# A change to a kernel

A Trainium2 kernel in raw Bass. Each change is traced through the code before it is run; then its result is given, and at the end why.

## The inputs

From the reference program:

~~~python
kernel_name = 'mk_macaron_d2_jaxref_r8_1704b8'
~~~

The reference program's inputs, by name, type and shape:

~~~text
L0_attn_x: float32 [4, 1024, 128]
L0_attn_w_qkv: float32 [128, 3072]
L0_attn_w_out: float32 [1024, 128]
L0_attn_ln_g: float32 [128]
L0_attn_ln_b: float32 [128]
L0_attn_mem_beta: float32 [1, 16, 1, 1]
L0_ffn_gate_w: float32 [8, 128]
L0_ffn_gate_b: float32 [8]
L0_ffn_w1: float32 [8, 256, 128]
L0_ffn_b1: float32 [8, 256]
L0_ffn_w3: float32 [8, 256, 128]
L0_ffn_b3: float32 [8, 256]
L0_ffn_w2: float32 [8, 128, 128]
L0_ffn_b2: float32 [8, 128]
L0_ffn_sw1: float32 [256, 128]
L0_ffn_sb1: float32 [256]
L0_ffn_sw3: float32 [256, 128]
L0_ffn_sb3: float32 [256]
L0_ffn_sw2: float32 [128, 128]
L0_ffn_sb2: float32 [128]
L1_attn_Wq: float32 [128, 128]
L1_attn_bq: float32 [128]
L1_attn_Wk: float32 [128, 128]
L1_attn_bk: float32 [128]
L1_attn_Wv: float32 [128, 128]
L1_attn_bv: float32 [128]
L1_attn_Wo: float32 [128, 128]
L1_attn_bo: float32 [128]
L1_attn_Wproj: float32 [128, 128]
L1_attn_bproj: float32 [128]
L1_attn_W1: float32 [64, 128]
L1_attn_b1: float32 [64]
L1_attn_W2: float32 [1, 64]
L1_attn_b2: float32 [1]
L1_ffn_Wr1: float32 [128, 32]
L1_ffn_br1: float32 [32]
L1_ffn_Wr2: float32 [32, 8]
L1_ffn_br2: float32 [8]
L1_ffn_Ws1: float32 [128, 512]
L1_ffn_bs1: float32 [512]
L1_ffn_Ws2: float32 [512, 128]
L1_ffn_bs2: float32 [128]
L1_ffn_We1: float32 [8, 128, 512]
L1_ffn_be1: float32 [8, 512]
L1_ffn_We2: float32 [8, 512, 128]
L1_ffn_be2: float32 [8, 128]
~~~

## The kernel

This version passes the check below. Parts that the changes do not touch are left out, as marked.

~~~python
from collections import namedtuple
from contextlib import ExitStack
import math
import numpy as np
import concourse.bass as bass
from concourse import mybir
F32 = mybir.dt.float32
F32R = mybir.dt.float32r
U32 = mybir.dt.uint32
I32 = mybir.dt.int32
ALU = mybir.AluOpType
ACT = mybir.ActivationFunctionType
AX = mybir.AxisListType
P = 128
BATCH, SEQ, D = 4, 1024, 128
SEG = 32
TILES = SEQ // SEG
GROUP = 4
TRIPS = TILES // GROUP
BLOCK = GROUP * P
HEADS, DH = 16, 64
PAIRS = HEADS // 2
INNER = HEADS * DH
E = 8
NE = E + 1
LN_EPS = 1e-5
def at(trip, per_trip, n):
    return trip * per_trip + n
def wait(eng, sem, value):
    if not isinstance(value, int) or value > 0:
        eng.wait_ge(sem, value)
def wait_alone(eng, sem, value, passed):
    if not isinstance(value, int) or value > 0:
        eng.wait_ge(sem, value)
        eng.sem_inc(passed, 1)
class Named:
    pass
def stage_sems(nc, ctx, prefix, names, **lists):
    make = lambda n: nc.alloc_semaphore(name=f"{prefix}_{n}")
    single = [make(n) for n in names.split()]
    several = [[make(f"{n}{k}") for k in range(count)] for n, count in lists.items()]
    def give_back():
        nc.clear_and_free_semaphores(single + [sem for sems in several for sem in sems])
        nc.all_engine_barrier()
    ctx.callback(give_back)
    return namedtuple(prefix, names.split() + list(lists))(*single, *several)
# ... lines 47 to 80 left out
    d.before = sb("d_before", [P, P])
# ... lines 82 to 129 left out
class Dispatch:
# ... lines 131 to 183 left out
    def pe_logits(self, pe, j):
# ... lines 185 to 187 left out
        for t in range(GROUP):
            last = nc.tensor.matmul(r.ps_l[:, t * E:(t + 1) * E], r.hidden[:, t * P:(t + 1) * P], self.w.router2[:, :], start=(t == 0), stop=True,
                                    skip_group_check=True)
# ... lines 191 to 359 left out
    def pe_starts(self, pe):
# ... lines 361 to 363 left out
        nc.tensor.matmul(r.ps_l[0:E, 64:64 + TABLE], d.before[0:E, 0:E], r.tile_count[:, 0:1].broadcast_to([E, TABLE]), start=True, stop=True,
                         skip_group_check=True).then_inc(s.start_ps, 1)
# ... lines 366 to 385 left out
    def pe_tables(self, pe):
# ... lines 387 to 389 left out
        nc.tensor.matmul(r.ps_l[0:1, 192:192 + TABLE], d.ones[0:E, 0:1], r.row_of[:, :], start=True, stop=True,
                         skip_group_check=True).then_inc(s.table_ps, 1)
# ... lines 392 to 426 left out
    r.part = sb("part", [P, 2, GROUP, E])
# ... lines 428 to 431 left out
    r.ps_l = ps("route_ps_l")
# ... lines 433 to 443 left out
class GatedDispatch(Dispatch):
# ... lines 445 to 457 left out
    def pe_logits(self, pe, j):
# ... lines 459 to 461 left out
        for t in range(GROUP):
            last = nc.tensor.matmul(r.ps_l[:, t * E:(t + 1) * E], r.xnT[j % 2][:, t * P:(t + 1) * P], self.w.router[:, :], start=(t == 0), stop=True,
                                    skip_group_check=True)
# ... lines 465 to 473 left out
    def dve_top2(self, dve, j):
# ... lines 475 to 490 left out
        wait_alone(dve, s.gate_step, k(6), s.passed)
# ... lines 492 to 500 left out
    def dve_pair(self, dve, j):
        nc, r, s = self.nc, self.r, self.s
        tiles = slice(j * GROUP, (j + 1) * GROUP)
        nc.vector.scalar_tensor_tensor(out=r.part[:, :, :, :], in0=r.score[:, :, :].unsqueeze(1).broadcast_to([P, 2, GROUP, E]), scalar=0.5, in1=r.hot[:, :, :, :],
                                       op0=ALU.mult, op1=ALU.mult).then_inc(s.gate_step, 1)
        dve.wait_ge(s.gate_step, at(j, GATED_STEPS, 9))
        nc.vector.tensor_reduce(r.xn[:, :, tiles, D + 1], r.part[:, :, :, :], AX.X, ALU.add).then_inc(s.weights_ready, 1)
# ... lines 508 to 513 stand in the diff
    with ExitStack() as ctx:
        sb = lambda name, shape, dt=F32: ctx.enter_context(nc.sbuf_tensor(f"g{call}_{name}", shape, dt))
# ... lines 516 to 519 left out
        r.ps_pos = ps_y[1]
        ps_t = [r.ps_x, r.ps_l]
        up = sb("up", [P, NE, 2, 2, 2, F], F32R)
# ... lines 523 to 539 left out
        block = ctx.enter_context(nc.Block())
# ... lines 541 to 559 left out
        def _(pool):
            pool_row_numbers(nc, r, s)
            dispatch.pool_rstd(pool, 0, 1, 0)
            dispatch.pool_rstd(pool, 1, 2, 1)
            dispatch.pool_rstd(pool, 2, 4, 2)
            dispatch.pool_bias(pool)
            pool.wait_ge(s.set_up, 4)
            for j in range(TRIPS):
                dispatch.pool_scatter(pool, j)
                if j == 1:
                    dispatch.pool_rstd(pool, 4, 8, 3)
            for i in range(MAX_TILES):
                dispatch.pool_tile_back(pool, i, K.pairs, x_tile, y_tile)
        @block.tensor
        def _(pe):
            def above(j, half):
                pe.wait_ge(s.x_high, j + 1)
                pe.wait_ge(s.x_low, j + 1)
                for k in (2 * half, 2 * half + 1):
                    _, m, part = PARTS[k]
# ... lines 580 to 582 left out
                    nc.tensor.matmul(ps_h[k][:, :], up[:, E, 0, m, part, :], x_lo[j % X_BLOCKS][:, :], start=False, stop=True).then_inc(s.h_full[k], 1)
            def below(j):
# ... lines 585 to 587 left out
                nc.tensor.matmul(ps_y[0][:, :], d.ones_r[:, :], r.down_bias[:, E, :].unsqueeze(1).broadcast_to([P, GROUP, D]), start=True, stop=False,
                                 skip_group_check=True)
                pe.wait_ge(s.a_ready, j + 1)
                for t in range(GROUP):
# ... lines 592 to 597 stand in the diff
                pe.wait_ge(s.bias_ready, 1)
            def turn_tile(i):
# ... lines 600 to 637 left out
            for j in range(TRIPS):
# ... lines 639 to 642 left out
                if j + 2 < TRIPS:
                    dispatch.pe_logits(pe, j + 2)
# ... lines 645 to 650 stand in the diff
                if j + 2 == TRIPS:
                    dispatch.pe_totals(pe)
# ... lines 653 to 656 left out
            for k, (_, m, part) in enumerate(PARTS):
                last = nc.tensor.matmul(r.ps_x[:, k * TABLE:(k + 1) * TABLE], natural[m][:, :, part], r.mine_tile[:, :], start=True, stop=True, skip_group_check=True)
# ... lines 659 to 741 left out
        def _(dve):
# ... lines 743 to 874 left out
            if not kept:
# ... lines 876 to 881 stand in the diff
        sb = lambda name, shape, dt=F32: ctx.enter_context(nc.sbuf_tensor(f"s{call}_{name}", shape, dt))
# ... lines 883 to 886 left out
        r.ps_pos = ps_y[1]
        ps_t = [r.ps_x, r.ps_l]
# ... lines 889 to 891 left out
        up = sb("up", [P, NE, 2, 512], F32R)
# ... lines 893 to 902 left out
        block = ctx.enter_context(nc.Block())
# ... lines 904 to 926 left out
        def _(pool):
            pool_row_numbers(nc, r, s)
            dispatch.pool_rstd(pool, 0, 1, 0)
            dispatch.pool_rstd(pool, 1, 2, 1)
            dispatch.pool_rstd(pool, 2, 4, 2)
            dispatch.pool_bias(pool)
            dispatch.pool_rstd(pool, 4, 8, 3)
            pool.wait_ge(s.set_up, 4)
            for j in range(TRIPS):
                dispatch.pool_scatter(pool, j)
            for i in range(MAX_TILES):
                dispatch.pool_tile_back(pool, i, K.pairs, x_tile, y_tile)
        @block.tensor
        def _(pe):
            def above(j, k):
                wait(pe, s.a_full[k], j)
                chunk = slice(k * P, (k + 1) * P)
# ... lines 944 to 949 stand in the diff
                    pe.wait_ge(s.bias_step, 4)
                nc.tensor.matmul(ps_y[0][:, :], d.ones_r[:, :], r.down_bias[:, E, :].unsqueeze(1).broadcast_to([P, GROUP, D]), start=True, stop=False,
                                 skip_group_check=True)
# ... lines 953 to 967 left out
            for j in range(TRIPS):
# ... lines 969 to 974 left out
                above(j, 0)
# ... lines 976 to 981 stand in the diff
                above(j, 3)
# ... lines 983 to 1199 left out
SOFT_STEPS = 5
# ... lines 1201 to 1219 left out
def memory_attention_stage(nc, K, io, kept):
# ... lines 1221 to 1223 left out
    with ExitStack() as ctx:
# ... lines 1225 to 1239 left out
        turned = [sb(f"turned_{n}", [P, PAIRS, P]) for n in "qk"]
        roped = [sb(f"roped_{n}", [P, PAIRS, P]) for n in "qk"]
# ... lines 1242 to 1259 left out
        block = ctx.enter_context(nc.Block())
# ... lines 1261 to 1265 left out
        def _(sp):
            sp.dma_start(w_out[:, :, :], io["L0_attn_w_out"].rearrange("(c p) d -> p c d", p=P)).then_inc(s.loaded, 16)
            sp.wait_ge(s.loaded, 16)
        @block.tensor
        def _(pe):
# ... lines 1271 to 1289 left out
            def fill_k_turned(f, half):
                pe.wait_ge(s.rot_done, at(f, 4, half + 1))
                fill(2 * half + 1, w_rot, INNER + 512 * half, s.k_turned_full)
            def fill_v(f):
                wait_alone(pe, s.x_split, at(f, 2, 2), s.passed)
# ... lines 1295 to 1300 left out
            def turn_phi(w, more):
                if more:
                    pe.wait_ge(s.xnT_ready, w + 2)
                for half in range(2):
                    pe.wait_ge(s.v_copied, at(w, 2, half + 1))
                    for k in range(4):
# ... lines 1307 to 1313 stand in the diff
                                                roped[1][rows[h % 2], h // 2, seg], start=True, stop=True, skip_group_check=True)
                last.then_inc(s.scores_full, 1)
            def recall(phiT, half):
                for k in range(4):
                    for r in range(2):
                        for b, seg in enumerate(segs):
                            last = nc.tensor.matmul(back_ps[seg, 2 * half + r, k * AUG:(k + 1) * AUG], phiT[rows[r], 4 * half + k, seg],
                                                    mem[rows[r], b, 4 * half + k, :], start=True, stop=True, skip_group_check=True)
                last.then_inc(s.back_full, 1)
            def recall_k(w):
                wait(pe, s.mem_done, 2 * w)
                wait_alone(pe, s.phi_ready, at(w, 2, 2), s.passed)
                recall(phi_kT, 0)
                wait_alone(pe, s.x_done, w, s.passed)
                recall(phi_kT, 1)
            def recall_q(w, half):
                wait_alone(pe, s.held_ready, at(w, 2, half + 1), s.passed)
# ... lines 1331 to 1406 left out
        def _(act):
# ... lines 1408 to 1438 left out
            def copy_v(f):
                wait(act, s.back_full, at(f, BACKS, -1))
                for half in range(2):
                    act.wait_ge(s.v_full, at(f, 2, half + 1))
                    nc.scalar.copy(v[:, 512 * half:512 * half + 512], front_ps[2 * half][:, :]).then_inc(s.v_copied, 1)
# ... lines 1444 to 1476 left out
        def _(pool):
            def rstd_of(f):
                wait_alone(pool, s.ln_mv, f + 1, s.passed)
# ... lines 1480 to 1483 left out
            def cosines(f, k, half):
                pool.wait_ge((s.q_copied, s.k_copied)[k], at(f, 2, half + 1))
                if half == 0:
# ... lines 1487 to 1496 stand in the diff
                if more:
# ... lines 1498 to 1500 left out
                if more:
# ... lines 1502 to 1509 stand in the diff
            for f in range(2):
                rstd_of(f)
# ... lines 1512 to 1518 stand in the diff
            def norm_1(f):
                nc.vector.bn_stats(stats[:, :], X[:, f, :]).then_inc(s.ln_stats, 1)
                wait_alone(dve, s.ln_stats, f + 1, s.passed)
                nc.vector.bn_aggr(mv[:, :], stats[:, :]).then_inc(s.ln_mv, 1)
            def norm_2(f):
                dve.wait_ge(s.ln_rstd, f + 1)
                wait(dve, s.xnT_full, f)
# ... lines 1526 to 1532 stand in the diff
                    dve.wait_ge(s.k_turned_full, at(f, 2, half + 1))
                nc.vector.tensor_tensor(turned[k][:, 4 * half:4 * half + 4, :], front_ps[2 * half + 1][:, :].rearrange("p (k t) -> p k t", t=P),
                                        wide(sin).broadcast_to([P, 4, P]), ALU.mult).then_inc(s.rot_done, 1)
# ... lines 1536 to 1543 left out
            def split_x(f):
                wait_alone(dve, s.x_split, at(f, 2, 1), s.passed)
                nc.vector.tensor_tensor(x_low[:, :], xnT[:, :], x_high[:, :].bitcast(F32), ALU.subtract).then_inc(s.x_split, 1)
            def softmax_1(w):
                step = lambda k: at(w, SOFT_STEPS, k)
# ... lines 1549 to 1557 left out
                nc.vector.tensor_reduce(smax[:, :], s_sb[:, :, :], AX.X, ALU.max).then_inc(s.soft_step, 1)
                dve.wait_ge(s.soft_step, step(1))
                nc.vector.tensor_tensor(s_sb[:, :, :], s_sb[:, :, :], smax[:, :].unsqueeze(2).broadcast_to([P, HEADS, SEG]),
                                        ALU.subtract).then_inc(s.soft_shift, 1)
            def softmax_2(w):
                step = lambda k: at(w, SOFT_STEPS, k)
                dve.wait_ge(s.soft_exp, w + 1)
                nc.vector.tensor_reduce(ssum[:, :], e_sb[:, :, :], AX.X, ALU.add).then_inc(s.soft_step, 1)
                dve.wait_ge(s.soft_step, step(2))
                nc.vector.reciprocal(srec[:, :], ssum[:, :]).then_inc(s.soft_step, 1)
                dve.wait_ge(s.soft_step, step(3))
                nc.vector.tensor_tensor(srec[:, :], srec[:, :], one_less_beta[:, :], ALU.mult).then_inc(s.soft_step, 1)
# ... lines 1570 to 1576 stand in the diff
                banks = back_ps[:, 2 * half:2 * half + 2, 0:4 * AUG].rearrange("p r (k e) -> p r k e", e=AUG)
                return banks[:, :, :, 0:DH], banks[:, :, :, DH]
            heads_of = lambda ap, half: ap[:, 8 * half:8 * half + 8].rearrange("p (k r) d -> p r k d", r=2)
            spread = lambda ap: ap.unsqueeze(3).broadcast_to([P, 2, 4, DH])
            def back_u(w, half):
                step = lambda k: at(w, 6, half + k)
# ... lines 1583 to 1585 left out
                dve.wait_ge(s.back_step, step(1))
# ... lines 1587 to 1591 left out
            def back_o(w, half):
                step = lambda k: at(w, 6, 2 + 2 * half + k)
# ... lines 1594 to 1605 left out
            def back_mem(w, half):
                dve.wait_ge(s.back_full, at(w, BACKS, 5 + half))
                part = mem[:, :, 4 * half:4 * half + 4, :]
                nc.vector.tensor_tensor(part, part, back_ps[:, :, 0:4 * AUG].rearrange("p b (c e) -> p b c e", e=AUG), ALU.add).then_inc(s.mem_done, 1)
# ... lines 1610 to 1612 left out
            def tile(w):
# ... lines 1614 to 1616 left out
                    norm_1(w + 2)
                softmax_1(w)
# ... lines 1619 to 1626 stand in the diff
                back_o(w, 1)
                if more:
# ... lines 1629 to 1634 stand in the diff
                if more:
                    front_rope(w + 1, 1, 1)
# ... lines 1637 to 1672 left out
B_HEADS, B_DH = 8, 16
WINDOW = 3
# ... lines 1675 to 1691 left out
        A = Named()
        A.wT = sb("wT", [P, len(WEIGHTS), P])
        A.w1T, A.w2T = sb("w1T", [P, 64]), sb("w2T", [64, 1])
        A.qk_bias, A.o_bias = sb("qk_bias", [P, 2, P]), sb("o_bias", [P, P])
        A.b1, A.b2 = sb("b1", [64, 1]), sb("b2", [P, 1])
        A.ones, A.row_ones = sb("ones", [P, P]), sb("row_ones", [P, P])
        A.band = sb("band", [P, 3, WINDOW * SEG])
        A.row_of = sb("row_of", [P, BATCH])
        A.tiny = sb("tiny", [P, 1])
        A.v = sb("v", [P, TILES + 2, P])
        A.qnT = sb("qnT", [P, TILES, P])
        A.knT = sb("knT", [P, TILES + 2, P])
        A.head_of = sb("head_of", [P, B_HEADS])
        A.soft = [sb(f"soft_{n}", [P, TILES, P]) for n in "qk"]
        A.softT = [soft[:, :, :].rearrange("p t d -> p (t d)").rearrange("p (b n) -> p b n", b=BATCH) for soft in A.soft]
        A.norms = sb("norms", [P, TILES, 2])
        A.use_inv = sb("use_inv", [P, 2])
        A.plogp = sb("plogp", [P, 1])
        A.joint = sb("joint", [P, B_HEADS // 2 * BATCH])
        A.gate = sb("gate", [P, 1])
        A.curv = sb("curv", [P, TILES])
# ... lines 1713 to 1721 left out
def band_projections(nc, K, A, io, kept):
    X, c = K.X, K.c
    with ExitStack() as ctx:
# ... lines 1725 to 1734 left out
        block = ctx.enter_context(nc.Block())
# ... lines 1736 to 1744 left out
        def _(sp):
            with nc.allow_non_contiguous_dma(reason="one element per partition"):
                for dst, src in ((A.qk_bias[:, 0, :], io["L1_attn_bq"].partition_broadcast(P)), (A.qk_bias[:, 1, :], io["L1_attn_bk"].partition_broadcast(P)),
                                 (A.o_bias[:, :], io["L1_attn_bo"].partition_broadcast(P)), (A.b1[:, :], io["L1_attn_b1"].unsqueeze(1)),
                                 (A.b2[:, :], io["L1_attn_b2"].partition_broadcast(P)), (A.w2T[:, :], io["L1_attn_W2"].rearrange("a k -> k a")),
                                 (A.row_ones[:, :], io["c_row_ones"]), (A.band[:, :, :], io["c_band"]), (A.row_of[:, :], io["c_row_of"]),
                                 (A.head_of[:, :], io["c_head_of"])):
                    sp.dma_start(dst, src).then_inc(s.loaded, 16)
            sp.wait_ge(s.loaded, 16 * SMALL)
        @block.tensor
        def _(pe):
# ... lines 1756 to 1765 left out
            def trip(j, p):
# ... lines 1767 to 1772 left out
                for t in range(GROUP):
                    last = nc.tensor.matmul(v_ps[:, t * P:(t + 1) * P], xs[p][:, t * P:(t + 1) * P], A.wT[:, 2, :], start=(t == 0), stop=True,
                                            skip_group_check=True)
# ... lines 1776 to 1810 left out
        def _(pool):
            def trip(j, p):
                pool.wait_ge(s.ln_mv, j + 1)
                nc.gpsimd.tensor_tensor(var[:, :], mv[:, :, 1], c.eps[:, 0:GROUP], ALU.add).then_inc(s.ln_var, 1)
                pool.wait_ge(s.ln_var, j + 1)
                nc.gpsimd.tensor_tensor(rstd[:, :], var[:, :], c.minus_half[:, 0:GROUP], ALU.pow).then_inc(s.ln_rstd, 1)
            in_trips(pool, trip)
# ... lines 1818 to 1885 left out
def band_queries(nc, K, A):
    c = K.c
    VECS = GROUP * 2 * B_HEADS
    with ExitStack() as ctx:
# ... lines 1890 to 1905 left out
        block = ctx.enter_context(nc.Block())
# ... lines 1907 to 1909 left out
        def _(pe):
            def products(j, p):
# ... lines 1912 to 1919 left out
                for t in range(GROUP):
                    last = nc.tensor.matmul(total_ps[:, 0:2 * P], A.row_ones[:, :], qks[p][:, t].rearrange("p m d -> p (m d)"),
                                            start=(first and t == 0), stop=(not first and not isinstance(j, int)) or t == GROUP - 1,
                                            skip_group_check=True)
# ... lines 1924 to 1973 left out
        def _(dve):
            by_vec = lambda ap, m: ap.rearrange("p (t m h) -> p t m h", t=GROUP, m=2)[:, :, m, :].unsqueeze(3).broadcast_to([P, GROUP, B_HEADS, B_DH])
            heads = lambda ap: ap.rearrange("p t (h d) -> p t h d", d=B_DH)
# ... lines 1977 to 2045 left out
def band_entropies(nc, K, A):
    GROUPS, PARTS = B_HEADS // 2, 4
    ROWS = SEQ // P
    STEPS = ROWS * 2
# ... lines 2050 to 2053 left out
    with ExitStack() as ctx:
# ... lines 2055 to 2063 left out
        s = stage_sems(nc, ctx, "be", "first_high first_low_q first_low_k rest_high rest_low joint_full log_ready summed row_summed entropy_step all_full biased", moved=2)
        block = ctx.enter_context(nc.Block())
# ... lines 2066 to 2069 left out
        def place_parts(eng, u, m, which=range(PARTS)):
# ... lines 2071 to 2095 left out
        def _(pool):
            pool.wait_ge(s.first_low_k, 1)
            for b in range(1, BATCH):
                for m in range(2):
                    nc.gpsimd.tensor_copy(high[m][:, b, :], A.softT[m][:, b, :]).then_inc(s.rest_high, 1)
                for m in range(2):
                    pool.wait_ge(s.rest_high, 2 * b - 1 + m)
                    nc.gpsimd.tensor_tensor(low[m][:, b, :], A.softT[m][:, b, :], high[m][:, b, :].bitcast(F32), ALU.subtract).then_inc(s.rest_low, 1)
            for j in range(TRIPS):
                tiles = K.X[:, j * GROUP:(j + 1) * GROUP, :]
                nc.gpsimd.tensor_tensor(tiles, tiles, A.o_bias[:, :].unsqueeze(1).broadcast_to([P, GROUP, P]), ALU.add).then_inc(s.biased, 1)
        @block.tensor
        def _(pe):
            def one_group(g):
                for b in range(BATCH):
                    pe.wait_ge(s.moved[b % 2], at(g, 32 * MOVES, 16 * MOVES * (b // 2 + 1)))
                    for k in range(STEPS):
                        i, half, step = k // 2, k % 2, b * STEPS + k
# ... lines 2114 to 2124 left out
        def _(act):
            def one_group(g):
                for k in range(BATCH * STEPS):
                    act.wait_ge(s.joint_full, at(g, BATCH * STEPS, k + 1))
                    wait(act, s.summed, at(g, BATCH * STEPS, k - DEPTH + 1))
                    nc.scalar.activation(logs[k % DEPTH][:, :, :], joint_ps[k % DEPTH][:, :, :], ACT.Ln, bias=A.tiny[:, :]).then_inc(s.log_ready, 1)
            for m in range(2):
                nc.scalar.copy(high[m][:, 0, :], A.softT[m][:, 0, :]).then_inc(s.first_high, 1)
            act.wait_ge(s.first_high, 2)
            place_parts(act, 0, 1, (0, 2))
            act.wait_ge(s.first_low_k, 1)
            place_parts(act, 0, 1, (1, 3))
            each_group(act, one_group)
# ... lines 2138 to 2162 left out
def band_windows(nc, K, A):
# ... lines 2164 to 2167 left out
    with ExitStack() as ctx:
# ... lines 2169 to 2171 left out
        spare = K.w0.turned[:, TILES:TILES + 3 * GROUP, :].rearrange("p (i t) d -> p i t d", t=GROUP)
# ... lines 2173 to 2177 left out
        outT, hid = rest[:, 0, :], out[0:64].rearrange("p t d -> p (t d)")
        v = [[rest[:, i, :].rearrange("p (t d) -> p t d", d=P) for i in (1, 2, 3)] + [spare[:, 1]],
# ... lines 2180 to 2191 stand in the diff
        two_left = lambda j: not isinstance(j, int) or j < TRIPS - 2
        def in_window_trips(eng, one_trip):
            one_trip(0, 0)
            with eng.Fori(0, TRIPS // 2 - 2) as i:
                one_trip(2 * i + 1, 1)
# ... lines 2197 to 2202 stand in the diff
                if t == 0:
                    pe.wait_ge(s.keys_of_act, j + 1)
                    pe.wait_ge(s.keys_of_dve, j + 1)
                wait_alone(pe, s.clipped, at(j, GROUP, t - 1), s.passed)
                for b in range(BATCH):
                    seg = slice(SEG * b, SEG * (b + 1))
                    for g in range(2):
                        last = nc.tensor.matmul(sim_ps[t % 2][seg, g, 0:4 * WIDE].rearrange("p (h k m) -> p h k m", h=4, k=WINDOW),
                                                qT[p][:, t * P + SEG * b:t * P + SEG * (b + 1)], kT[p][:, 4 * g:4 * g + 4, t:t + WINDOW, seg],
                                                start=True, stop=True, skip_group_check=True)
                last.then_inc(s.sim_full, 1)
            def turn_exps(j, t):
                wait_alone(pe, s.expT_ready, at(j, GROUP, t), s.passed)
                wait_alone(pe, s.masked, at(j, GROUP, t + 1), s.passed)
                for h in range(B_HEADS):
                    last = nc.tensor.transpose(exp_ps[0:WIDE, h // 4, h % 4 * P:(h % 4 + 1) * P], expd[:, t, h, :], c.ident[:, :])
# ... lines 2219 to 2225 stand in the diff
                    for b in range(BATCH):
                        last = nc.tensor.matmul(o_ps[SEG * b:SEG * (b + 1), t * P + h * B_DH:t * P + (h + 1) * B_DH],
                                                expT[t % 2][:, h * P + SEG * b:h * P + SEG * (b + 1)], v[p][b][0:WIDE, t, h * B_DH:(h + 1) * B_DH],
                                                start=True, stop=True, skip_group_check=True)
                last.then_inc(s.o_full, 1)
            def turn(j):
                pe.wait_ge(s.out_ready, j + 1)
                wait(pe, s.z_ready, j)
                for t in range(GROUP):
                    last = nc.tensor.transpose(tail_ps[:, t * P:(t + 1) * P], out[:, t, :], c.ident[:, :])
                last.then_inc(s.outT_full, 1)
            def hidden(j):
                pe.wait_ge(s.outT_ready, j + 1)
                nc.tensor.matmul(tail_ps[0:64, :], A.w1T[:, :], outT[:, :], start=True, stop=True).then_inc(s.h_full, 1)
            def curvature(j):
                pe.wait_ge(s.h_ready, j + 1)
# ... lines 2242 to 2244 left out
            def project(j):
                pe.wait_ge(s.curv_ready, j + 1)
                for t in range(GROUP):
                    last = nc.tensor.matmul(tail_ps[:, t * P:(t + 1) * P], outT[:, t * P:(t + 1) * P], A.wT[:, 4, :], start=(t == 0), stop=True,
                                            skip_group_check=True)
# ... lines 2250 to 2273 left out
        def _(act):
            def key(j, p, h):
                wait_alone(act, s.sim_full, at(j, GROUP, -GROUP), s.passed)
                nc.scalar.activation(kT[p][:, h, :, :], A.knT[:, bass.ds(j * GROUP, KEYS), :], ACT.Identity, scale=A.head_of[:, h:h + 1])
            def queries(j, p):
                nc.scalar.copy(qT[p][:, :], A.qnT[:, bass.ds(j * GROUP, GROUP), :].rearrange("p t d -> p (t d)")).then_inc(s.keys_of_act, 1)
            def keys(j, p):
                for h in OF_ACT:
                    key(j, p, h)
                queries(j, p)
            def roots(j, t):
                act.wait_ge(s.clipped, at(j, GROUP, t + 1))
                nc.scalar.activation(dist[:, t], dist[:, t], ACT.Sqrt).then_inc(s.roots, 1)
            def exps(j, t):
# ... lines 2288 to 2299 left out
            def tail_2(j):
                act.wait_ge(s.h_full, j + 1)
                wait(act, s.curv_full, j)
                nc.scalar.activation(hid, tail_ps[0:64, :], ACT.Relu, bias=A.b1[:, :]).then_inc(s.h_ready, 1)
            def tail_3(j):
                act.wait_ge(s.z_full, j + 1)
                nc.scalar.copy(A.soft[0][:, bass.ds(j * GROUP, GROUP), :], tail_ps[:, :].rearrange("p (t d) -> p t d", d=P)).then_inc(s.z_ready, 1)
            def trip(j, p):
                for t in range(GROUP):
                    exps(j, t)
                if two_left(j):
                    for h in OF_ACT[0:2]:
                        key(j + 2, p, h)
# ... lines 2313 to 2315 left out
                if two_left(j):
                    for h in OF_ACT[2:4]:
                        key(j + 2, p, h)
                keep_exps(j, 1)
# ... lines 2320 to 2327 stand in the diff
                    roots(j + 1, 0)
                    roots(j + 1, 1)
                keep_exps(j, 3)
                if not last_of(j):
                    roots(j + 1, 2)
                    roots(j + 1, 3)
# ... lines 2334 to 2344 left out
        def _(dve):
# ... lines 2346 to 2357 left out
            def factors(j):
                step = lambda k: at(j, 4, k)
                dve.wait_ge(s.summed, at(j, GROUP, GROUP))
                nc.vector.reciprocal(erec[:, :], esum[:, :]).then_inc(s.esum_step, 1)
                dve.wait_ge(s.esum_step, step(1))
                nc.vector.tensor_scalar(grec[:, :], erec[:, :], A.gate[:, :], None, ALU.mult).then_inc(s.esum_step, 1)
                dve.wait_ge(s.esum_step, step(2))
                nc.vector.tensor_tensor(eden[:, :], grec[:, :], esum[:, :], ALU.mult).then_inc(s.esum_step, 1)
                dve.wait_ge(s.esum_step, step(3))
                nc.vector.tensor_scalar(eden[:, :], eden[:, :], 1e-10, None, ALU.add).then_inc(s.esum_step, 1)
                dve.wait_ge(s.esum_step, step(4))
                nc.vector.reciprocal(eden[:, :], eden[:, :]).then_inc(s.recip_ready, 1)
                dve.wait_ge(s.recip_ready, j + 1)
                nc.vector.tensor_tensor(factor[:, :], eden[:, :], grec[:, :], ALU.mult).then_inc(s.factor_ready, 1)
            def output(j):
                dve.wait_ge(s.factor_ready, j + 1)
                dve.wait_ge(s.o_full, at(j, GROUP, GROUP))
                wait(dve, s.curv_full, j)
                nc.vector.tensor_tensor(out[:, :, :].rearrange("p t (h d) -> p (t h) d", d=B_DH), o_ps[:, :].rearrange("p (r d) -> p r d", d=B_DH),
                                        factor[:, :].unsqueeze(2).broadcast_to([P, ROWS_T, B_DH]), ALU.mult).then_inc(s.out_ready, 1)
# ... lines 2378 to 2414 stand in the diff
            output(TRIPS - 1)
            curvature(TRIPS - 1)
def band_sum(nc, K, A):
    X = K.X
    with ExitStack() as ctx:
# ... lines 2420 to 2422 left out
        s = stage_sems(nc, ctx, "bs", "curved_ready social_full exp_ready step")
        block = ctx.enter_context(nc.Block())
        @block.scalar
        def _(act):
            nc.scalar.activation(curved[:, :], A.curv[:, :], ACT.Sigmoid, bias=A.b2[:, :]).then_inc(s.curved_ready, 1)
            act.wait_ge(s.social_full, 1)
            nc.scalar.activation(penalty[:, 0:1], sum_ps[:, 0:1], ACT.Exp, scale=-1.0 / 0.5 / (BATCH * SEQ)).then_inc(s.exp_ready, 1)
        @block.tensor
        def _(pe):
            pe.wait_ge(s.step, 1)
            nc.tensor.matmul(sum_ps[:, 0:1], A.ones[:, :], social[:, :], start=True, stop=True).then_inc(s.social_full, 1)
        @block.vector
        def _(dve):
            dve.wait_ge(s.curved_ready, 1)
            nc.vector.tensor_reduce(social[:, :], curved[:, :], AX.X, ALU.add).then_inc(s.step, 1)
            dve.wait_ge(s.exp_ready, 1)
            nc.vector.tensor_scalar(penalty[:, 1:2], penalty[:, 0:1], 0.5, 1.5, ALU.max, ALU.min).then_inc(s.step, 1)
            dve.wait_ge(s.step, 2)
            nc.vector.tensor_scalar(penalty[:, 2:3], penalty[:, 1:2], -1.0, 1.0, ALU.mult, ALU.add).then_inc(s.step, 1)
            dve.wait_ge(s.step, 3)
            nc.vector.tensor_scalar(penalty[:, 3:4], penalty[:, 2:3], -0.3, 1.0, ALU.mult, ALU.add).then_inc(s.step, 1)
            dve.wait_ge(s.step, 4)
            nc.vector.scalar_tensor_tensor(out=X[:, :, :], in0=A.soft[0][:, :, :], scalar=penalty[:, 3:4], in1=X[:, :, :],
                                           op0=ALU.mult, op1=ALU.add).then_inc(s.step, 1)
def load_stage(nc, K, io):
    X, c, w0 = K.X, K.c, K.w0
    with ExitStack() as ctx:
# ... lines 2450 to 2455 left out
        block = ctx.enter_context(nc.Block())
        up = [natural[:, m * 2 * NE:(m + 1) * 2 * NE, :].rearrange("p (e two) d -> p e two d", two=2) for m in range(2)]
        down = natural[:, 4 * NE:5 * NE, :]
        quads = [(i, min(4, BLOCKS - i)) for i in range(0, BLOCKS, 4)]
        turned = w0.turned[:, :, :].rearrange("p k f -> p (k f)")
        @block.sync
        def _(sp):
            for dst, name in ((c.ident, "c_ident"), (c.iota, "c_iota"), (c.minus_half, "c_minus_half"), (c.eps, "c_eps")):
                sp.dma_start(dst[:, :], io[name]).then_inc(s.const, 16)
            for m, (routed, shared) in enumerate((("L0_ffn_w1", "L0_ffn_sw1"), ("L0_ffn_w3", "L0_ffn_sw3"))):
                sp.dma_start(up[m][:, 0:E], io[routed].rearrange("e (p two) d -> p e two d", two=2)).then_inc(s.natural, 16)
                sp.dma_start(up[m][:, E], io[shared].rearrange("(p two) d -> p two d", two=2)).then_inc(s.natural, 16)
            sp.dma_start(down[:, 0:E, :], io["L0_ffn_w2"].rearrange("e d f -> d e f")).then_inc(s.natural, 16)
            sp.dma_start(down[:, E, :], io["L0_ffn_sw2"]).then_inc(s.natural, 16)
            sp.dma_start(gate_natural[:, :], io["L0_ffn_gate_w"]).then_inc(s.natural, 16)
            for b in range(BATCH):
                sp.dma_start(X[SEG * b:SEG * (b + 1), :, :], io["L0_attn_x"][b].rearrange("(w n) d -> n w d", n=SEG)).then_inc(s.x, 16)
            store_pads(nc, sp, K)
            sp.wait_ge(s.x, 16 * BATCH)
            sp.wait_ge(K.d.filled, 16)
        @block.scalar
        def _(act):
            n = 0
            with nc.allow_non_contiguous_dma(reason="biases, one element per partition"):
                for dst, src in ((w0.b1[:, 0:E, :], io["L0_ffn_b1"].rearrange("e (p two) -> p e two", two=2)),
                                 (w0.b1[:, E, :], io["L0_ffn_sb1"].rearrange("(p two) -> p two", two=2)),
                                 (w0.b3[:, 0:E, :], io["L0_ffn_b3"].rearrange("e (p two) -> p e two", two=2)),
                                 (w0.b3[:, E, :], io["L0_ffn_sb3"].rearrange("(p two) -> p two", two=2)),
                                 (w0.router_bias[:, :], io["L0_ffn_gate_b"].partition_broadcast(P))):
                    act.dma_start(dst, src).then_inc(s.small, 16)
                    n += 16
            act.wait_ge(s.small, n)
        @block.tensor
        def _(pe):
            pe.wait_ge(s.const, 64)
            pe.wait_ge(s.natural, 16 * 7)
            for q, (first, count) in enumerate(quads):
                if q >= 2:
                    pe.wait_ge(s.kept, q - 1)
                for k in range(count):
                    last = nc.tensor.transpose(banks[q % 2][:, k * P:(k + 1) * P], natural[:, first + k, :], c.ident[:, :])
                last.then_inc(s.turned, 1)
            pe.wait_ge(s.kept, len(quads) - 1)
            nc.tensor.transpose(banks[len(quads) % 2][:, 0:E], gate_natural[:, :], c.ident[0:E, 0:E]).then_inc(s.turned, 1)
        @block.gpsimd
        def _(pool):
            pool_dispatch_tables(nc, pool, K.d)
        @block.vector
        def _(dve):
            for q, (first, count) in enumerate(quads):
                dve.wait_ge(s.turned, q + 1)
                if first < 4 * NE:
                    nc.vector.tensor_copy(turned[:, first * P:(first + count) * P], banks[q % 2][:, 0:count * P]).then_inc(s.kept, 1)
                else:
                    nc.vector.tensor_scalar(turned[:, first * P:(first + count) * P], banks[q % 2][:, 0:count * P], 1.0 / SHARP, None,
                                            ALU.mult).then_inc(s.kept, 1)
            dve.wait_ge(s.turned, len(quads) + 1)
            nc.vector.tensor_copy(w0.router[:, :], banks[len(quads) % 2][:, 0:E]).then_inc(s.kept, 1)
# ... lines 2514 to 2530 left out
    w0.turned = sb("w0_turned", [P, 5 * NE, P])
# ... lines 2532 to 2565 left out
def constants():
# ... lines 2567 to 2569 left out
    key = np.arange(WINDOW * SEG) - SEG
# ... lines 2571 to 2591 left out
~~~

## The check

Each version is built for the chip and then run in the instruction-level simulator with its race detector on. The run must end, and the outputs must be finite and agree with the reference within bounds. A version can fail by a data race, a semaphore race, a deadlock, NaN or inf, wrong values, a read of memory that it has not written, or a refusal by the build. The simulator fills memory that was never written with NaN and refuses most reads of bytes that still belong to an earlier tile.

## Change 1, to the kernel above

~~~diff
--- before.py
+++ after.py
@@ -508,6 +508,7 @@
 GATED_STEPS = 9
 def gated_stage(nc, K, call, io, kept, load_early):
     F = 128
+    AWAKE = 4
     EXPERTS = [E] + list(range(E))
     PARTS = (("g3", 1, 0), ("l3", 1, 1), ("g1", 0, 0), ("l1", 0, 1))
     X, c, d, w = K.X, K.c, K.d, K.w0
@@ -592,6 +593,11 @@
                     last = nc.tensor.matmul(ps_y[0][:, t * D:(t + 1) * D], a[:, t * P:(t + 1) * P], w.w2T[:, E, :], start=False, stop=True,
                                             skip_group_check=True)
                 last.then_inc(s.y_full, 1)
+            def keep_awake(j):
+                pe.wait_ge(s.slots_ready, j)
+                for _ in range(AWAKE):
+                    nc.tensor.matmul(r.ps_pos[:, :], up[:, E, 0, 0, 0, :], up[:, E, 0, :, :, :].rearrange("p a b f -> p (a b f)"), start=True, stop=True,
+                                     skip_group_check=True)
             def banks_free():
                 pe.wait_ge(s.x_high, TRIPS)
                 pe.wait_ge(s.table_ready, 1)
@@ -645,6 +651,8 @@
                 if j:
                     below(j - 1)
                 if j + 1 < TRIPS:
+                    if j:
+                        keep_awake(j + 1)
                     dispatch.pe_positions(pe, j + 1)
                 if j + 3 < TRIPS:
                     dispatch.pe_transpose(pe, j + 3)
@@ -876,6 +884,7 @@
                 dispatch.dve_back(dve, back)
 def silu_stage(nc, K, call, io, kept, load_early, out):
     CH = 4
+    AWAKE = 6
     EXPERTS = [E] + list(range(E))
     X, c, d, w = K.X, K.c, K.d, K.w1
     with ExitStack() as ctx:
@@ -944,6 +953,10 @@
                 nc.tensor.matmul(ps_h[k][:, :], up[:, E, 0, chunk], x_hi[j % X_BLOCKS][:, :], start=True, stop=False)
                 nc.tensor.matmul(ps_h[k][:, :], up[:, E, 1, chunk], x_hi[j % X_BLOCKS][:, :], start=False, stop=False)
                 nc.tensor.matmul(ps_h[k][:, :], up[:, E, 0, chunk], x_lo[j % X_BLOCKS][:, :], start=False, stop=True).then_inc(s.h_full[k], 1)
+            def keep_awake(j):
+                pe.wait_ge(s.shift_ready, j)
+                for _ in range(AWAKE):
+                    nc.tensor.matmul(r.ps_l[:, :], up[:, E, 0, 0:P], up[:, E, 0, :], start=True, stop=True, skip_group_check=True)
             def below(j):
                 wait(pe, s.x_done, j)
                 if j == 0:
@@ -976,6 +989,7 @@
                 if j + 1 < TRIPS:
                     dispatch.pe_positions(pe, j + 1)
                 if j + 2 < TRIPS:
+                    keep_awake(j + 2)
                     dispatch.pe_logits(pe, j + 2)
                 above(j, 1)
                 above(j, 2)
@@ -1307,7 +1321,7 @@
                         last = nc.tensor.transpose(front_ps[2 * half][:, k * P:(k + 1) * P], phi_kT[:, 4 * half + k, :], c.ident[:, :])
                     last.then_inc(s.phik_full, 1)
             def scores(f):
-                wait_alone(pe, s.rope_done, at(f, 2, 2), s.passed)
+                wait_alone(pe, s.rope_done, at(f, 3, 3), s.passed)
                 for h in range(HEADS):
                     for seg in segs:
                         last = nc.tensor.matmul(front_ps[1 + 2 * (h % 2)][seg, (h // 2) * SEG:(h // 2 + 1) * SEG], roped[0][rows[h % 2], h // 2, seg],
@@ -1487,10 +1501,14 @@
                     wait(pool, s.scores_full, f)
                 part = slice(4 * half, 4 * half + 4)
                 nc.gpsimd.tensor_tensor(roped[k][:, part, :], raw[k][:, part, :], wide(cos).broadcast_to([P, 4, P]), ALU.mult).then_inc(s.cos_done, 1)
-            def rope_sum(f, k):
-                pool.wait_ge(s.cos_done, at(f, 4, 2 * k + 2))
-                pool.wait_ge(s.rot_done, at(f, 4, 2 * k + 2))
-                nc.gpsimd.tensor_tensor(roped[k][:, :, :], roped[k][:, :, :], turned[k][:, :, :], ALU.add).then_inc(s.rope_done, 1)
+            def rope_sum(f, k, part, halves_done):
+                pool.wait_ge(s.cos_done, at(f, 4, 2 * k + halves_done))
+                pool.wait_ge(s.rot_done, at(f, 4, 2 * k + halves_done))
+                nc.gpsimd.tensor_tensor(roped[k][:, part, :], roped[k][:, part, :], turned[k][:, part, :], ALU.add).then_inc(s.rope_done, 1)
+            def rope_sums(f):
+                rope_sum(f, 0, slice(0, 8), 2)
+                rope_sum(f, 1, slice(0, 4), 1)
+                rope_sum(f, 1, slice(4, 8), 2)
             def tile(w):
                 more = not (isinstance(w, int) and w == TILES - 1)
                 norm = more and not (isinstance(w, int) and w == TILES - 2)
@@ -1502,8 +1520,7 @@
                     cosines(w + 1, 0, 1)
                     cosines(w + 1, 1, 0)
                     cosines(w + 1, 1, 1)
-                    rope_sum(w + 1, 0)
-                    rope_sum(w + 1, 1)
+                    rope_sums(w + 1)
             nc.gpsimd.memset(mem[:, :, :, :], 0.0).then_inc(s.emptied, 1)
             pool.wait_ge(s.emptied, 1)
             nc.gpsimd.memset(mem[:, :, :, DH:AUG], 1e-6).then_inc(s.set_up, 1)
@@ -1512,7 +1529,7 @@
             for k in range(2):
                 cosines(0, k, 0)
                 cosines(0, k, 1)
-                rope_sum(0, k)
+            rope_sums(0)
             in_tiles(pool, tile)
         @block.vector
         def _(dve):
@@ -1526,7 +1543,7 @@
                 nc.vector.tensor_scalar(xn[:, :], X[:, f, :], mv[:, 0:1], rstd[:, :], ALU.subtract, ALU.mult).then_inc(s.xn_ready, 1)
             def front_rope(f, k, half):
                 if half == 0:
-                    wait(dve, s.rope_done, at(f, 2, k) - 1)
+                    wait(dve, s.rope_done, at(f, 3, (-2, 0)[k]))
                 if k == 0:
                     dve.wait_ge(s.q_full, at(f, 4, 2 * half + 2))
                 else:
@@ -1570,7 +1587,8 @@
                 dve.wait_ge(s.soft_step, step(4))
                 nc.vector.tensor_tensor(e_sb[:, :, :], e_sb[:, :, :], srec[:, :].unsqueeze(2).broadcast_to([P, HEADS, SEG]),
                                         ALU.mult).then_inc(s.soft_step, 1)
-                dve.wait_ge(s.soft_step, step(5))
+            def softmax_turn(w):
+                dve.wait_ge(s.soft_step, at(w, SOFT_STEPS, 5))
                 wait(dve, s.back_full, at(w, BACKS, -1))
                 nc.vector.transpose(eT[:, :, :].rearrange("p h m -> p (h m)"), e_sb[:, :, :].rearrange("p h m -> p (h m)")).then_inc(s.pT_ready, 1)
             def answer(half):
@@ -1619,8 +1637,8 @@
                 if not (isinstance(w, int) and w == 0):
                     back_x(w - 1)
                 back_u(w, 0)
+                softmax_2(w)
                 back_u(w, 1)
-                softmax_2(w)
                 back_o(w, 0)
                 if more:
                     split_x(w + 1)
@@ -1629,6 +1647,7 @@
                     front_rope(w + 1, 0, 0)
                     front_rope(w + 1, 0, 1)
                 back_mem(w, 0)
+                softmax_turn(w)
                 if more:
                     front_rope(w + 1, 1, 0)
                 back_mem(w, 1)
@@ -2180,12 +2199,13 @@
              [spare[:, 2]] + [sb(f"v{b}", [WIDE, GROUP, P]) for b in range(1, BATCH)]]
         esum, erec, grec, eden = (sb(n, [P, ROWS_T]) for n in ("esum", "erec", "grec", "eden"))
         factor = sb("factor", [P, ROWS_T])
-        OF_ACT, OF_DVE = range(0, 5), range(5, 8)
+        V_LANDED = 16 * BATCH * WINDOW
+        OF_ACT, OF_DVE = range(0, 4), range(4, 8)
         sim_ps = [ctx.enter_context(nc.psum_tensor(f"bw_sim{i}", [P, 2, 512], F32)) for i in range(2)]
         exp_ps = ctx.enter_context(nc.psum_tensor("bw_exp", [P, 2, 512], F32))
         o_ps, tail_ps = (ctx.enter_context(nc.psum_tensor(f"bw_{n}", [P, 512], F32)) for n in ("o", "tail"))
-        s = stage_sems(nc, ctx, "bw", "passed keys_of_act keys_of_dve v_ready sim_full clipped roots exps masked expT_full expT_ready summed esum_step recip_ready factor_ready "
-                                     "o_full out_ready outT_full outT_ready h_full h_ready curv_full curv_ready z_full z_ready")
+        s = stage_sems(nc, ctx, "bw", "passed keys_of_act keys_of_dve sim_full clipped roots exps masked expT_full expT_ready summed esum_step recip_ready factor_ready "
+                                     "o_full out_ready outT_full outT_ready h_full h_ready curv_full curv_ready z_full z_ready", v_landed=2)
         block = ctx.enter_context(nc.Block())
         first_of = lambda j: isinstance(j, int) and j == 0
         last_of = lambda j: isinstance(j, int) and j == TRIPS - 1
@@ -2197,6 +2217,15 @@
                 one_trip(2 * i + 2, 0)
             for j in range(TRIPS - 3, TRIPS):
                 one_trip(j, j % 2)
+        @block.sync
+        def _(sp):
+            for j in range(TRIPS):
+                if j >= 2:
+                    sp.wait_ge(s.o_full, GROUP * (j - 1))
+                for b in range(BATCH):
+                    for k in range(WINDOW):
+                        sp.dma_start(v[j % 2][b][SEG * k:SEG * (k + 1), :, :],
+                                     A.v[SEG * b:SEG * (b + 1), j * GROUP + k:j * GROUP + k + GROUP, :]).then_inc(s.v_landed[j % 2], 16)
         @block.tensor
         def _(pe):
             def scores(j, p, t):
@@ -2219,7 +2248,7 @@
                 last.then_inc(s.expT_full, 1)
             def values(j, p, t):
                 if t == 0:
-                    pe.wait_ge(s.v_ready, j + 1)
+                    pe.wait_ge(s.v_landed[p], V_LANDED // 2 * j + V_LANDED // 2 * (2 - p))
                     wait(pe, s.out_ready, j)
                 wait_alone(pe, s.expT_ready, at(j, GROUP, t + 1), s.passed)
                 for h in range(B_HEADS):
@@ -2320,8 +2349,6 @@
                 if not first_of(j):
                     tail_2(j - 1)
                 if two_left(j):
-                    for h in OF_ACT[4:]:
-                        key(j + 2, p, h)
                     queries(j + 2, p)
                 keep_exps(j, 2)
                 if not last_of(j):
@@ -2378,37 +2405,29 @@
             def curvature(j):
                 dve.wait_ge(s.curv_full, j + 1)
                 nc.vector.tensor_copy(A.curv[:, bass.ds(j * GROUP, GROUP)], tail_ps[:, 0:GROUP]).then_inc(s.curv_ready, 1)
-            def keys(j, p):
+            def keys(j, p, heads):
                 wait(dve, s.sim_full, at(j, GROUP, -GROUP))
-                for h in OF_DVE:
+                for h in heads:
                     last = nc.vector.tensor_scalar(kT[p][:, h, :, :], A.knT[:, bass.ds(j * GROUP, KEYS), :], A.head_of[:, h:h + 1], None, ALU.mult)
-                last.then_inc(s.keys_of_dve, 1)
-            def copy_v(j, p):
-                wait(dve, s.o_full, at(j, GROUP, -GROUP))
-                for b in range(BATCH):
-                    for k in range(WINDOW):
-                        last = nc.vector.tensor_copy(v[p][b][SEG * k:SEG * (k + 1), :, :], A.v[SEG * b:SEG * (b + 1), bass.ds(j * GROUP + k, GROUP), :])
-                last.then_inc(s.v_ready, 1)
+                if h == OF_DVE[-1]:
+                    last.then_inc(s.keys_of_dve, 1)
             def trip(j, p):
                 weights(j, 0)
                 if not first_of(j):
                     output(j - 1)
                 weights(j, 1)
                 for t in range(GROUP):
+                    if t < 2 and two_left(j):
+                        keys(j + 2, p, OF_DVE[2 * t:2 * t + 2])
                     if not last_of(j):
                         squared(j + 1, t)
                     if t + 2 < GROUP:
                         weights(j, t + 2)
-                    if t == 1 and not last_of(j):
-                        copy_v(j + 1, 1 - p)
                     if t == 2 and not first_of(j):
                         curvature(j - 1)
                 factors(j)
-                if two_left(j):
-                    keys(j + 2, p)
-            keys(0, 0)
-            copy_v(0, 0)
-            keys(1, 1)
+            keys(0, 0, OF_DVE)
+            keys(1, 1, OF_DVE)
             for t in range(GROUP):
                 squared(0, t)
             in_window_trips(dve, trip)
~~~

### Trace

1. Hunks in order.
 - Gated stage: `keep_awake(j)` waits `slots_ready` and fills bank `r.ps_pos`. It is called before `pe_positions(j + 1)` for j >= 1.
 - Silu stage: a similar function waits `shift_ready` and fills `r.ps_l` before `pe_logits(j + 2)`.
 - Memory attention: `rope_done` counts 3 per tile instead of 2, and Pool sums k=1 in halves. The DVE and PE waits are rewritten.
 - Softmax: the transpose moves into `softmax_turn`, called after `back_mem(w, 0)`. `softmax_2` moves before `back_u(w, 1)`.
 - Windows: SP DMAs replace `copy_v`, and `v_landed[2]` replaces `v_ready`. Head 4 moves from ACT to DVE, and the DVE keys run in two parts.

2. Gated operands. `up` is `[P, NE, 2, 2, 2, F]`, so `up[:, E, 0, 0, 0, :]` is [128,128] and the moving slice is 2*2*128 = 512 columns, one full bank of fp32. Both are F32R. `above(0, ...)` already read all four (m, part) planes at index 0, and the first call comes at j=1. The bytes exist by then.

3. Does the filler overwrite positions that are still being read? At j=1 the call is `keep_awake(2)`, so `slots_ready >= 2`; at j=6 it is `keep_awake(7)`, so 7. With one increment per trip, that means the slots of trips 0..j are done before the bank is filled. `below` uses `ps_y[0]`, another bank, and `pe_positions` follows on the same queue. The Trainium skill's PSUM page says matmuls complete in program order, so the junk lands before the positions. The increment of `slots_ready` and the body of `pe_positions` are left out. The name and the argument fit a release of this bank.

4. Silu operands. `up[:, E, 0, 0:P]` is [128,128] and `up[:, E, 0, :]` is 512 wide. `above(j, 0)` precedes, and `above(j, 1)` to `above(j, 3)` carry no load wait of their own, so whatever admitted the first chunk seems to cover all four. At j=0 the call waits `shift_ready >= 2`; at j=5, 7. `pe_logits` writes columns t*E with `start=(t == 0)`, and that start clears the written bits of the whole bank over all four quadrants. The other columns keep junk that no printed line reads before `pe_starts` writes its own with `start=True`. Where the hidden layer's product lands is left out. If it shared `ps_l`, the wait would not cover its reader; nothing printed shows that.

5. Could `shift_ready >= 2` at j=0 wait on later work? Logits for 0 and 1 must have been issued before the loop, as only `j + 2` is issued inside it. The shifts of trips 0 and 1 then do not need trip 2. No cycle is seen.

6. `rope_done`. Per tile f the increments are 3f+1 (k=0), 3f+2 (k=1, first half) and 3f+3. `scores` waits `at(f, 3, 3)` = 3f+3: all sums. `front_rope(f, 0, 0)` waits 3f-2 = 3(f-1)+1, the previous reader of `turned[0]`. `front_rope(f, 1, 0)` waits 3f, both halves of `turned[1]`. At f=0 these are -2 and 0, and `wait` skips them.

7. Half sums. The first k=1 sum waits `cos_done` and `rot_done` at 4f+3. Pool issues cosines (0,0), (0,1), (1,0), (1,1), so the third is k=1 half 0; the DVE in the loop issues `front_rope` in the same order. The second waits 4f+4. The slices 0:4 and 4:8 match the halves. At f=0 all cosines now precede the sums. Cosines need only the copies of q and k, and `fill_k_turned` needs `rot_done`, which is made by DVE without a current sum. No cycle arises from that.

8. Softmax order. `softmax_2` keeps steps 5w+1..5w+5 in the same sequence. `back_u` uses `back_step` with its order of halves unchanged. A hang would need ACT's exp to sit behind something that `back_u(w, 1)` produces; the ACT lines are left out.

9. Does the later `pT_ready` block PE? Before `softmax_turn(w)` DVE now needs `back_full` at positions up to 5 of tile w, through `back_mem(w, 0)`. The consumer of `eT` is guarded by `at(w, BACKS, -1)`, the next-to-last increment of the previous tile. `back_mem` takes positions 5 and 6, after recall's four, so the local product falls at the next-to-last position, behind both if that increment is 7 of 8. PE then makes 5 without `pT_ready`. BACKS is in left-out lines, so this is inference. The following `soft_shift` on DVE still comes after the transpose, so `e_sb` keeps its protection for exp of w+1.

10. V loads. Each trip issues 4*3 = 12 DMAs, 192 on its parity semaphore. The PE wait is 96j + 96(2-p): j=0 gives 192, j=1 gives 96+96 = 192, j=4 gives 384+192 = 576 (third even trip), j=7 gives 672+96 = 768 (fourth odd). All match (j-p)/2+1 loads. Is a count filled early by trip j+2? SP waits `o_full >= 4(j+1)` before loading j+2, which follows the last value product of j. Two trips never share a semaphore in flight. The Trainium skill's DMA page asks for exactly this separation.

11. V ranges. At j=7, k=2 the source is tiles 30..33, and `A.v` has 34. Destination partitions are 32k..32k+31, up to 96, dim 0 only, with 512 contiguous floats. SP at j=2 waits 4, the whole of trip 0, before reusing parity 0. `A.v` is filled in an earlier stage, and `stage_sems` closes stages with an all-engine barrier. PE waits for all loads of trips 6 and 7, so the clear of semaphores comes after them. `v_landed=2` makes a two-element field through `lists`.

12. Removed `v_ready`. `copy_v` also held PE behind DVE. `values` still waits `out_ready` for `o_ps` and `expT_ready` for `expT`, so those hazards remain closed.

13. Keys. ACT takes heads 0-3 in slices 0:2 and 2:4; DVE takes 4,5 at t=0 and 6,7 at t=1. The increment fires once, at h=7. For j=0 the early write of trip 2 waits `sim_full >= 4`, all of trip 0's scores. Those were already needed by `squared(0, 3)`, so there is neither overwrite nor stall. For j=5 keys(7) waits 24; j=6 and 7 skip. PE waits `keys_of_dve >= j + 1`, matching 8 increments.

14. The counts that can be checked all agree. The riskiest new access is the filler write to the whole `r.ps_l` bank, closed as far as shown by `pe.wait_ge(s.shift_ready, j)`. Next is the delayed `pT_ready`, which the order of `back_full` allows. No fault follows from the printed lines, so the forecast is a pass, with doubt left for the unseen bodies.

Verdict before the run: it passes the check (chance of passing: 77 in 100).

### Result

The version passed the check.

## Why change 1 passed

A near version failed with a semaphore race:

~~~text
SemaphoreRace: PE (I-23371) waits for semaphore $116 bw_v_ready >= 192, which can be met by SP (I-23205) (incremented it to 16), SP (I-23206) (incremented it to 32), SP (I-23207) (incremented it to 48), SP (I-23208) (incremented it to 64), SP (I-23209) (incremented it to 80), SP (I-23210) (incremented it to 96), SP (I-23211) (incremented it to 112), SP (I-23212) (incremented it to 128), SP (I-23213) (incremented it to 144), SP (I-23214) (incremented it to 160), SP (I-23215) (incremented it to 176), SP (I-23216) (incremented it to 192) and also by SP (I-23217) (incremented it to 208), SP (I-23218) (incremented it to 224), SP (I-23219) (incremented it to 240), SP (I-23220) (incremented it to 2 [cut]
~~~

From that version to this one:

~~~diff
--- before.py
+++ after.py
@@ -509,4 +509,5 @@
 def gated_stage(nc, K, call, io, kept, load_early):
     F = 128
+    AWAKE = 4
     EXPERTS = [E] + list(range(E))
     PARTS = (("g3", 1, 0), ("l3", 1, 1), ("g1", 0, 0), ("l1", 0, 1))
@@ -593,4 +594,9 @@
                                             skip_group_check=True)
                 last.then_inc(s.y_full, 1)
+            def keep_awake(j):
+                pe.wait_ge(s.slots_ready, j)
+                for _ in range(AWAKE):
+                    nc.tensor.matmul(r.ps_pos[:, :], up[:, E, 0, 0, 0, :], up[:, E, 0, :, :, :].rearrange("p a b f -> p (a b f)"), start=True, stop=True,
+                                     skip_group_check=True)
             def banks_free():
                 pe.wait_ge(s.x_high, TRIPS)
@@ -646,4 +652,6 @@
                     below(j - 1)
                 if j + 1 < TRIPS:
+                    if j:
+                        keep_awake(j + 1)
                     dispatch.pe_positions(pe, j + 1)
                 if j + 3 < TRIPS:
@@ -877,4 +885,5 @@
 def silu_stage(nc, K, call, io, kept, load_early, out):
     CH = 4
+    AWAKE = 6
     EXPERTS = [E] + list(range(E))
     X, c, d, w = K.X, K.c, K.d, K.w1
@@ -945,4 +954,8 @@
                 nc.tensor.matmul(ps_h[k][:, :], up[:, E, 1, chunk], x_hi[j % X_BLOCKS][:, :], start=False, stop=False)
                 nc.tensor.matmul(ps_h[k][:, :], up[:, E, 0, chunk], x_lo[j % X_BLOCKS][:, :], start=False, stop=True).then_inc(s.h_full[k], 1)
+            def keep_awake(j):
+                pe.wait_ge(s.shift_ready, j)
+                for _ in range(AWAKE):
+                    nc.tensor.matmul(r.ps_l[:, :], up[:, E, 0, 0:P], up[:, E, 0, :], start=True, stop=True, skip_group_check=True)
             def below(j):
                 wait(pe, s.x_done, j)
@@ -977,4 +990,5 @@
                     dispatch.pe_positions(pe, j + 1)
                 if j + 2 < TRIPS:
+                    keep_awake(j + 2)
                     dispatch.pe_logits(pe, j + 2)
                 above(j, 1)
@@ -1308,5 +1322,5 @@
                     last.then_inc(s.phik_full, 1)
             def scores(f):
-                wait_alone(pe, s.rope_done, at(f, 2, 2), s.passed)
+                wait_alone(pe, s.rope_done, at(f, 3, 3), s.passed)
                 for h in range(HEADS):
                     for seg in segs:
@@ -1488,8 +1502,12 @@
                 part = slice(4 * half, 4 * half + 4)
                 nc.gpsimd.tensor_tensor(roped[k][:, part, :], raw[k][:, part, :], wide(cos).broadcast_to([P, 4, P]), ALU.mult).then_inc(s.cos_done, 1)
-            def rope_sum(f, k):
-                pool.wait_ge(s.cos_done, at(f, 4, 2 * k + 2))
-                pool.wait_ge(s.rot_done, at(f, 4, 2 * k + 2))
-                nc.gpsimd.tensor_tensor(roped[k][:, :, :], roped[k][:, :, :], turned[k][:, :, :], ALU.add).then_inc(s.rope_done, 1)
+            def rope_sum(f, k, part, halves_done):
+                pool.wait_ge(s.cos_done, at(f, 4, 2 * k + halves_done))
+                pool.wait_ge(s.rot_done, at(f, 4, 2 * k + halves_done))
+                nc.gpsimd.tensor_tensor(roped[k][:, part, :], roped[k][:, part, :], turned[k][:, part, :], ALU.add).then_inc(s.rope_done, 1)
+            def rope_sums(f):
+                rope_sum(f, 0, slice(0, 8), 2)
+                rope_sum(f, 1, slice(0, 4), 1)
+                rope_sum(f, 1, slice(4, 8), 2)
             def tile(w):
                 more = not (isinstance(w, int) and w == TILES - 1)
@@ -1503,6 +1521,5 @@
                     cosines(w + 1, 1, 0)
                     cosines(w + 1, 1, 1)
-                    rope_sum(w + 1, 0)
-                    rope_sum(w + 1, 1)
+                    rope_sums(w + 1)
             nc.gpsimd.memset(mem[:, :, :, :], 0.0).then_inc(s.emptied, 1)
             pool.wait_ge(s.emptied, 1)
@@ -1513,5 +1530,5 @@
                 cosines(0, k, 0)
                 cosines(0, k, 1)
-                rope_sum(0, k)
+            rope_sums(0)
             in_tiles(pool, tile)
         @block.vector
@@ -1527,5 +1544,5 @@
             def front_rope(f, k, half):
                 if half == 0:
-                    wait(dve, s.rope_done, at(f, 2, k) - 1)
+                    wait(dve, s.rope_done, at(f, 3, (-2, 0)[k]))
                 if k == 0:
                     dve.wait_ge(s.q_full, at(f, 4, 2 * half + 2))
@@ -1571,5 +1588,6 @@
                 nc.vector.tensor_tensor(e_sb[:, :, :], e_sb[:, :, :], srec[:, :].unsqueeze(2).broadcast_to([P, HEADS, SEG]),
                                         ALU.mult).then_inc(s.soft_step, 1)
-                dve.wait_ge(s.soft_step, step(5))
+            def softmax_turn(w):
+                dve.wait_ge(s.soft_step, at(w, SOFT_STEPS, 5))
                 wait(dve, s.back_full, at(w, BACKS, -1))
                 nc.vector.transpose(eT[:, :, :].rearrange("p h m -> p (h m)"), e_sb[:, :, :].rearrange("p h m -> p (h m)")).then_inc(s.pT_ready, 1)
@@ -1620,6 +1638,6 @@
                     back_x(w - 1)
                 back_u(w, 0)
+                softmax_2(w)
                 back_u(w, 1)
-                softmax_2(w)
                 back_o(w, 0)
                 if more:
@@ -1630,4 +1648,5 @@
                     front_rope(w + 1, 0, 1)
                 back_mem(w, 0)
+                softmax_turn(w)
                 if more:
                     front_rope(w + 1, 1, 0)
@@ -2186,6 +2205,6 @@
         exp_ps = ctx.enter_context(nc.psum_tensor("bw_exp", [P, 2, 512], F32))
         o_ps, tail_ps = (ctx.enter_context(nc.psum_tensor(f"bw_{n}", [P, 512], F32)) for n in ("o", "tail"))
-        s = stage_sems(nc, ctx, "bw", "passed keys_of_act keys_of_dve v_ready sim_full clipped roots exps masked expT_full expT_ready summed esum_step recip_ready factor_ready "
-                                     "o_full out_ready outT_full outT_ready h_full h_ready curv_full curv_ready z_full z_ready")
+        s = stage_sems(nc, ctx, "bw", "passed keys_of_act keys_of_dve sim_full clipped roots exps masked expT_full expT_ready summed esum_step recip_ready factor_ready "
+                                     "o_full out_ready outT_full outT_ready h_full h_ready curv_full curv_ready z_full z_ready", v_landed=2)
         block = ctx.enter_context(nc.Block())
         first_of = lambda j: isinstance(j, int) and j == 0
@@ -2207,5 +2226,5 @@
                     for k in range(WINDOW):
                         sp.dma_start(v[j % 2][b][SEG * k:SEG * (k + 1), :, :],
-                                     A.v[SEG * b:SEG * (b + 1), j * GROUP + k:j * GROUP + k + GROUP, :]).then_inc(s.v_ready, 16)
+                                     A.v[SEG * b:SEG * (b + 1), j * GROUP + k:j * GROUP + k + GROUP, :]).then_inc(s.v_landed[j % 2], 16)
         @block.tensor
         def _(pe):
@@ -2230,5 +2249,5 @@
             def values(j, p, t):
                 if t == 0:
-                    pe.wait_ge(s.v_ready, V_LANDED * j + V_LANDED)
+                    pe.wait_ge(s.v_landed[p], V_LANDED // 2 * j + V_LANDED // 2 * (2 - p))
                     wait(pe, s.out_ready, j)
                 wait_alone(pe, s.expT_ready, at(j, GROUP, t + 1), s.passed)
~~~

The easiest place to break was the new SP load of `v`. Loads of trip 1 are issued without waiting for trip 0's, because `if j >= 2` skips the wait. In the near version both trips incremented `s.v_ready`, and PE waited `V_LANDED * j + V_LANDED`, 192 at j=0. The message says that this 192 "can be met by" the first twelve DMAs "and also by" the next ones, which take the count to 208 and beyond. So 192 does not prove that trip 0's twelve loads landed. The Trainium skill's DMA page gives the rule: engines finish independently, so use one semaphore per in-flight slot.

Here each parity has its own: `.then_inc(s.v_landed[j % 2], 16)`. PE waits `V_LANDED // 2 * j + V_LANDED // 2 * (2 - p)`, which is 192 for j=0 and j=1, 384 for j=2 and 768 for j=7: exactly the loads of that parity so far. Trip j+2 cannot add early, since SP first waits `s.o_full` for `GROUP * (j - 1)`, which at trip j+2 is 4(j+1), all value matmuls of trip j. Those follow PE's wait on the landed count, so no later increment of that semaphore can meet it.

On a chip. No chip run of this version is shown, and a pass in the simulator leaves that open.

The trace in hindsight. The forecast was right, and step 10 decided it: separate parities, counts 192, 192, 576 and 768, and the `o_full` wait that keeps trip j+2 out. One count in step 8 is false: it gives `softmax_2` the steps 5w+1..5w+5, but 5w+1 is the max reduction in `softmax_1`, and `softmax_2` makes only 5w+2..5w+5. The order of the increments is unchanged, so the step's conclusion stands. In step 9 "at(w, BACKS, -1)" is called "the next-to-last increment of the previous tile". With `trip * per_trip + n` it is BACKS*w - 1, which is indeed next-to-last, so the words hold; its "7 of 8" remains a guess, as BACKS is left out. Steps 3, 4, 5, 8 and 9 rested on left-out bodies or guesses; step 2 inferred the load of `up`, and step 11 the filling of `A.v`. The pass settles those doubts for the simulator only: no race at the fillers and no deadlock from the later `pT_ready`.

To carry over. When copies on an engine are replaced by DMAs loaded ahead into two buffers, check that each buffer has its own completion semaphore (or that the increments of one buffer's load are ordered after the wait for the other's, or after the increments which that wait counts, or that the wait takes the total of both loads), that the wait equals all increments issued so far on it, and that the next load of that buffer is held until after that wait and after the last read of the buffer.
